# A change to a kernel

A Trainium2 kernel in raw Bass. Each change is traced through the code before it is run; then its result is given, and at the end why.

## The inputs

From the reference program:

~~~python
kernel_name = 'mk_macaron_d1_jaxref_r8_1a96ea'
~~~

The reference program's inputs, by name, type and shape:

~~~text
L0_attn_x: float32 [2, 1024, 128]
L0_attn_W_dkv: float32 [128, 32]
L0_attn_W_uk: float32 [32, 512]
L0_attn_W_uv: float32 [32, 512]
L0_attn_W_dq: float32 [128, 64]
L0_attn_W_uq: float32 [64, 512]
L0_attn_W_qr: float32 [64, 256]
L0_attn_W_kr: float32 [128, 32]
L0_attn_W_out: float32 [512, 128]
L0_attn_idx_wq: float32 [128, 256]
L0_attn_idx_wk: float32 [128, 64]
L0_attn_idx_w: float32 [4]
L0_attn_raw_delta: float32 [16]
L0_ffn_w_qkv: float32 [128, 384]
L0_ffn_w_o: float32 [128, 128]
L0_ffn_g1: float32 [128]
L0_ffn_b1: float32 [128]
L0_ffn_wg: float32 [128, 8]
L0_ffn_w1: float32 [8, 128, 512]
L0_ffn_bb1: float32 [8, 512]
L0_ffn_w2: float32 [8, 512, 128]
L0_ffn_bb2: float32 [8, 128]
L0_ffn_g2: float32 [128]
L0_ffn_b2: float32 [128]
~~~

## The kernel

This version passes the check below. Parts that the changes do not touch are left out, as marked.

~~~python
from contextlib import ExitStack
import numpy as np
import concourse.bass as bass
from concourse import mybir
F32 = mybir.dt.float32
BF16 = mybir.dt.bfloat16
U32 = mybir.dt.uint32
ALU = mybir.AluOpType
ACT = mybir.ActivationFunctionType
AX_X = mybir.AxisListType.X
P = 128
B, L, D = 2, 1024, 128
TOK = B * L
NT = TOK // P
TB = L // P
BANK = 512
NG = TOK // BANK
H, HD = 16, 8
PAIRS = B * H // 2
E, F = 8, 512
# ... lines 21 to 32 stand in the diff
NSEL = KTS - LW
HALF = DR // 2
BT = 16
NB = L // BT
GB = BT // 4
LP = L + P - BT
ROWKV = DC + 2 * DR
# ... lines 40 to 49 stand in the diff
    q, k = np.arange(P)[:, None], np.arange(P)[None, :]
    sel = LW + np.arange(NSEL)[None, :]
    override = sel > q
    g, h, t = (a.reshape(-1, 1) for a in np.meshgrid(np.arange(GB), np.arange(NH), np.arange(4), indexing="ij"))
# ... lines 54 to 86 left out
        at[n] = (off, v.shape[1])
        off += v.shape[1]
    return at, off
def build(nc, ins, const_ap, rot_ap, out):
# ... lines 91 to 98 stand in the diff
            return ctx.enter_context(nc.sbuf_tensor(name, shape, dt))
        def sem(name):
            return ctx.enter_context(nc.semaphore(name))
        bank = [ctx.enter_context(nc.psum_tensor(f"bank{i}", [P, BANK], F32)) for i in range(8)]
# ... lines 103 to 106 left out
        ident = cst("ident")
# ... lines 108 to 120 left out
        neghalf = sb("neghalf", [P, NT])
# ... lines 122 to 144 left out
        views = {}
        def view(part, shape, dt=F32, rows=P):
            n = int(np.prod(shape)) * (2 if dt == BF16 else 4) // 4
            off = views.get(part, 0)
            views[part] = off + n
            assert off + n <= ARENA // 4, (part, off + n)
            v = arena[0:rows, off:off + n]
            v = v if dt == F32 else v.bitcast(dt)
            if len(shape) == 1:
                return v
# ... lines 155 to 167 stand in the diff
        maxrest = view("ffn", (2, TB))
        MB = view("ffn", (TB, P), BF16)
# ... lines 170 to 177 stand in the diff
        KL = view("sel", (B, LP), rows=96)
        KVS = view("sel", (NT, ROWKV))
        G = [view("sel", (GB, ROWKV)) for i in range(4)]
        QS = [view("sel", (P,), rows=96) for i in range(2)]
        GTS = [view("sel", (GB, P), rows=ROWKV) for i in range(2)]
        PRD = view("sel", (GB, 2 * DR))
        SM = [view("sel", (2 * P,)) for i in range(2)]
        PB = [view("sel", (2 * P,)) for i in range(2)]
# ... lines 186 to 192 stand in the diff
        best = view("sel", (4, 8))
        bidx = view("sel", (4, 8)).bitcast(U32)
        bidf = view("sel", (2, NSEL))
        views["sel2"] = views["sel"]
        QI = view("sel", (2, TOK))
        KI = view("sel", (TOK,))
# ... lines 199 to 203 left out
        MU, MUS, QT, T1, QRD, QRL = ATTf[:, 0:L], ATTf[:, L:], HNf[:, 0:L], HNf[:, L:], XNf[:, 0:L], XNf[:, L:]
        lg = sb("lg", [P, NT, E])
        pr = sb("pr", [P, NT, E])
        top8 = sb("top8", [P, NT, 8])
        idx8 = sb("idx8", [P, NT, 8], U32)
        idxf = sb("idxf", [P, NT, 2])
# ... lines 210 to 215 stand in the diff
        var_ready, rstd_ready = sem("var_ready"), sem("rstd_ready")
        xn_ready, h_ready = sem("xn_ready"), sem("h_ready")
# ... lines 218 to 227 stand in the diff
        a_done, gelu_done, y_done, acc_done = (sem(n) for n in ("a_done", "gelu_done", "y_done", "acc_done"))
        ew_loaded = [sem(f"ew_loaded{i}") for i in range(2)]
        x_ready = sem("x_ready")
        stored = sem("stored")
        raw_loaded, uqk_turned, uqk_ready, prep_done, prep_ready = (sem(n) for n in ("raw_loaded", "uqk_turned", "uqk_ready", "prep_done", "prep_ready"))
        delta_loaded, sig_ready, ang_ready, trig_ready, rot_sel_ready = (sem(n) for n in ("delta_loaded", "sig_ready", "ang_ready", "trig_ready", "rot_sel_ready"))
        qi_done, qi_ready, ki_done, ki_ready = (sem(n) for n in ("qi_done", "qi_ready", "ki_done", "ki_ready"))
        kv_done, kv_log, kv_ready, kv_stored, kv_padded = (sem(n) for n in ("kv_done", "kv_log", "kv_ready", "kv_stored", "kv_padded"))
        si_done, relu_done, sc_used, best_ready, i_turned, idx_ready = (sem(n) for n in ("si_done", "relu_done", "sc_used", "best_ready", "i_turned", "idx_ready"))
        rot_loaded, rot_ready, cq_done, cq_ready = (sem(n) for n in ("rot_loaded", "rot_ready", "cq_done", "cq_ready"))
        kt_done, kt_log, kt_mu, kt_c, kl_ready = (sem(n) for n in ("kt_done", "kt_log", "kt_mu", "kt_c", "kl_ready"))
        qt_done, qt_ready, mu_done, mu_log, mu_ready, qr_ready = (sem(n) for n in ("qt_done", "qt_ready", "mu_done", "mu_log", "mu_ready", "qr_ready"))
        q_placed = sem("q_placed")
        vw_loaded = [sem(f"vw_loaded{i}") for i in range(4)]
        gathered = [sem(f"gathered{i}") for i in range(4)]
        staged = sem("staged")
        qs_ready, rot_done, gt_done, gts_ready, s_done, sm_ready = (sem(n) for n in ("qs_ready", "rot_done", "gt_done", "gts_ready", "s_done", "sm_ready"))
# ... lines 245 to 259 stand in the diff
        def sp_expert(sp, c, e, buf):
            if not isinstance(e, int) or c or e >= 2:
                sp.wait_ge(y_done, Y0 + NG * E * c + NG * (e - 1))
            w1e = w1_d[e] if isinstance(e, int) else w1_d[bass.ds(e, 1)].rearrange("a d f -> (a d) f")
            w2e = w2_d[e] if isinstance(e, int) else w2_d[bass.ds(e, 1)].rearrange("a p c d -> p (a c) d")
            sp.dma_start(W1[buf], w1e).then_inc(ew_loaded[buf], 16)
            sp.dma_start(W2[buf], w2e).then_inc(ew_loaded[buf], 16)
        def sp_ffn(sp, c):
            if c:
# ... lines 269 to 290 stand in the diff
        def sp_sel(sp):
            sp.wait_ge(x_ready, 1)
            for dst, src in ((RAW[0:DCQ, 0:NH * DH], attn["W_uq"]), (RAW[0:DC, NH * DH:2 * NH * DH], attn["W_uk"]),
                             (RAW[0:DC, 2 * NH * DH:3 * NH * DH], attn["W_uv"])):
                sp.dma_start(dst, src).then_inc(raw_loaded, 16)
            sp.wait_ge(kv_ready, 4)
            for b in range(B):
                base = b * LP
                sp.dma_start(kv_rows[base + LW:base + LW + L].rearrange("(t p) n -> p t n", p=P),
                             KVS[:, b * TB:(b + 1) * TB, :]).then_inc(kv_stored, 16)
                sp.dma_start(kv_rows[base:base + LW], KVS[0:LW, b * TB, :]).then_inc(kv_stored, 16)
                tail = LP - LW - L
                sp.dma_start(kv_rows[base + LW + L:base + LP], KVS[0:tail, b * TB, :]).then_inc(kv_stored, 16)
# ... lines 304 to 306 left out
            for n in range(2 * B):
                g, b = n // B, n % B
                for src, row, ready in ((QT, 0, qt_ready), (QRD, DC, qr_ready), (QRL, DC + DR, qr_ready)):
                    sp.wait_ge(ready, 2 * (n + 1))
                    for h in range(4):
                        sp.dma_start(QALL[row:row + DC, 4 * g + h, b * L:(b + 1) * L], src[h * DC:(h + 1) * DC, :]).then_inc(q_placed, 16)
            sp.wait_ge(kv_stored, 16 * 3 * B)
            with sp.Fori(0, B) as b:
                with sp.Fori(0, NB // 4) as i:
                    for k in range(4):
                        sp.wait_ge(ob_done, C0 + b * NB + i * 4 + k - 3)
                        sp.dma_start(VW[k], kv_rows[bass.ds(b * LP + i * (4 * BT) + k * BT, P), 0:DC]).then_inc(vw_loaded[k], 16)
        def pool_rstd(pool, n):
            pool.wait_ge(var_ready, n + 1)
            pool.tensor_tensor(rstd[:, :], vareps[:, :], neghalf[:, :], ALU.pow).then_inc(rstd_ready, 1)
        def pool_fill(pool, c):
            pool.memset(VA[:, :, :, :, HD:STRIP], 0.0)
# ... lines 324 to 388 stand in the diff
                r = (2 * s + hf) * STRIP
# ... lines 390 to 418 stand in the diff
            for n in range(8):
                if n % 2 == 0:
                    pe.wait_ge(xt_ready, NG * n_turn + n // 2 + 1)
# ... lines 422 to 425 left out
            for g in range(NG):
                for t in range(4):
                    m = pe.matmul(bank[g][:, t * P:(t + 1) * P], XT[:, (4 * g + t) * P:(4 * g + t + 1) * P],
                                  w_qkv[:, 2 * D:3 * D], start=True, stop=True)
# ... lines 430 to 445 stand in the diff
                    m = pe.transpose(bank[gq][:, t * P:(t + 1) * P], ATT[:, 4 * gq + t, :], ident)
                m.then_inc(turned, 1)
            for gq in range(NG):
# ... lines 449 to 463 left out
            for gq in range(NG):
                pe.wait_ge(wt_ready, NG * c + gq + 1)
                for t in range(4):
                    m = pe.matmul(bank[4 + gq][:, t * P:(t + 1) * P], WT[:, (4 * gq + t) * P:(4 * gq + t + 1) * P],
                                  bb2[:, :], start=True, stop=True)
                m.then_inc(b2_done, 1)
            pe.wait_ge(acc0_ready, NG * (c + 1))
# ... lines 471 to 476 stand in the diff
                if tb < NG:
                    for f in range(FC):
                        n = E * NG * FC * c + e * (NG * FC) + tb * FC + f
                        pe.wait_ge(gelu_done, GELU0 + n - 3)
                        pe.matmul(bank[f][:, :], W1[buf][:, f * P:(f + 1) * P], XT[:, tb * BANK:(tb + 1) * BANK],
                                  start=True, stop=True).then_inc(a_done, 1)
                if tb >= 1:
                    u = E * NG * c + e * NG + tb - 1
                    pe.wait_ge(gelu_done, GELU0 + (u + 1) * FC)
                    pe.wait_ge(acc_done, ACC0 + u - 1)
# ... lines 487 to 492 left out
        def pe_sel(pe):
# ... lines 494 to 528 left out
            for tile in range(NT):
                b, w = tile // TB, (tile % TB) * P + LW
                for h in range(NIH):
# ... lines 532 to 535 left out
                    for half in range((w + BANK - 1) // BANK):
                        lo, hi = half * BANK, min(w, (half + 1) * BANK)
# ... lines 538 to 544 left out
            pe.wait_ge(idx_ready, 4 * NT)
# ... lines 546 to 551 left out
            for n in range(2 * B):
                g, b = n // B, n % B
                for half in range(2):
# ... lines 555 to 558 left out
                    for sw in range(2):
                        if n >= 1:
                            pe.wait_ge(mu_ready, 4 * (n - 1) + 2 * half + sw + 1)
                        pe.matmul(bank[2 + 2 * half + sw][:, :], WQR[:, sw, g * P:(g + 1) * P], CQ[:, blk], start=True, stop=True)\
                          .then_inc(mu_done, 1)
            pe.wait_ge(mu_ready, 4 * 2 * B)
            pe.wait_ge(qt_ready, 2 * 2 * B)
            run_blocks(pe, pe_ahead, pe_block)
            pe.wait_ge(oa_ready, C0 + B * NB)
# ... lines 568 to 574 left out
        def pe_index(pe, tile):
            pe.wait_ge(best_ready, tile + 1)
            if tile >= 1:
                pe.wait_ge(idx_ready, 4 * tile)
            pe.transpose(bank[6][0:NSEL, 0:P], bidf[:, tile % 2, :], ident).then_inc(i_turned, 1)
# ... lines 580 to 593 left out
        def pe_local(pe, b, n, k):
            pe.wait_ge(qs_ready, n + 1)
            pe.wait_ge(sm_ready, C0 + n - 1)
            keys = KL.rearrange("p b t -> p (b t)")
            pe.matmul(bank[k % 2][:, 0:P], QS[k % 2], keys[:, bass.ds(n * BT + b * (LP - L), P)], start=True, stop=True)
        def pe_gt(pe, n, k):
            pe.wait_ge(rot_done, n + 1)
            pe.wait_ge(gts_ready, C0 + n - 1)
# ... lines 602 to 604 left out
        def pe_sel_scores(pe, n, k):
            pe.wait_ge(gts_ready, C0 + n + 1)
# ... lines 607 to 610 left out
        def pe_block(pe, b, n, k, early, ahead):
# ... lines 612 to 616 left out
            pe.wait_ge(pts_ready, C0 + n - 1)
# ... lines 618 to 623 left out
            pe.wait_ge(oa_ready, C0 + n - 1)
            pe.wait_ge(pts_ready, C0 + n + 1)
            o = bank[6 + k % 2]
            pe.matmul(o[0:DC, 0:P], VW[k], PTS[k % 2][:, 0:P], start=True, stop=True)
            for g in range(GB):
                m = pe.matmul(o[0:DC, g * STRIP:(g + 1) * STRIP], G[k][:, g, 0:DC], PTS[k % 2][:, P + g * STRIP:P + (g + 1) * STRIP],
                              start=False, stop=True, skip_group_check=True)
            m.then_inc(ob_done, 1)
        def visit16(n, k):
            return n * 4 + (16 - 4 * k)
        def act_turn(act, n):
# ... lines 635 to 660 stand in the diff
            for n in range(9):
                if n < 8:
                    act.wait_ge(qk_done, 8 * c + n + 1)
                    blk = slice((n // 2) * BANK, (n // 2 + 1) * BANK)
                    act.activation((qparts, kparts)[n % 2][:, 0, blk], bank[4 + n % 4][:, :], ACT.Copy).then_inc(p1_done, 1)
                if n >= 1:
# ... lines 667 to 669 left out
                    act.activation((qparts, kparts)[m % 2][:, 1, blk], rest[:, m % 2, :], ACT.Copy).then_inc(p2_done, 1)
            for g in range(NG):
                act.wait_ge(v_done, NG * c + g + 1)
                b, t0 = 4 * g // TB, 4 * g % TB
                for t in range(4):
# ... lines 675 to 688 stand in the diff
            act.activation(lg[:, :, :], lg[:, :, :], ACT.Exp).then_inc(eg_ready, 1)
            for gq in range(NG):
                act.wait_ge(w8_turned, NG * c + gq + 1)
                act.activation(WT[:, gq * BANK:(gq + 1) * BANK], bank[gq][0:E, :], ACT.Copy).then_inc(wt_ready, 1)
# ... lines 693 to 699 left out
        def act_expert(act, c, e, buf):
            act.activation(bias1[buf][:, :], bb1[:, :, :].rearrange("p e f -> p (e f)")[:, bass.ds(e * FC, FC)], ACT.Copy)
            act.drain()
            for tb in range(NG):
                u = E * NG * c + e * NG + tb
                act.wait_ge(y_done, Y0 + u - 1)
                for f in range(FC):
                    act.wait_ge(a_done, u * FC + f + 1)
                    act.activation(H1[tb % 2][:, f, :], bank[f][:, :], ACT.Gelu_apprx_tanh,
                                   bias=bias1[buf][:, f:f + 1]).then_inc(gelu_done, 1)
        def act_log(act, dst, src, done):
# ... lines 711 to 714 left out
            act.activation(dst, dst, ACT.Ln, bias=1.0).then_inc(done, 1)
        def act_sel(act):
            act_turn(act, 3)
            act.wait_ge(uqk_turned, 1)
            act.activation(UQT[:, :, :].rearrange("p a b -> p (a b)"), bank[4][:, 0:NH // 2 * DCQ], ACT.Copy).then_inc(uqk_ready, 1)
            act.activation(UKT[:, :, :].rearrange("p a b -> p (a b)"), bank[5][:, 0:NH // 2 * DC], ACT.Copy).then_inc(uqk_ready, 1)
            act.activation(UVT[:, :, :].rearrange("p a b -> p (a b)"), bank[5][:, NH // 2 * DC:NH * DC], ACT.Copy).then_inc(uqk_ready, 1)
            act.wait_ge(prep_done, 1)
            for k in range(2):
                act.activation(AQ[:, :].rearrange("p (j s c) -> p s j c", s=2, c=DC)[:, k],
                               bank[6 + k][0:DCQ, 0:NH // 2 * DC].rearrange("p (j c) -> p j c", c=DC), ACT.Copy).then_inc(prep_ready, 1)
            for k in range(2):
                act.activation(MO[:, :, :].rearrange("p (j s) d -> p s j d", s=2)[:, k],
                               bank[4 + k][0:DC, :].rearrange("p (j d) -> p j d", d=D), ACT.Copy).then_inc(prep_ready, 1)
            for n in range(8):
                act.wait_ge(qi_done, n + 1)
                act.activation(QI[:, n % 2, (n // 2) * BANK:(n // 2 + 1) * BANK], bank[n][:, :], ACT.Copy).then_inc(qi_ready, 1)
            for q in range(4):
                act.wait_ge(kv_done, q + 1)
                src = bank[4 + q][:, :].rearrange("p (t n) -> p t n", n=P)[:, :, 0:2 * DR]
                act_log(act, KVS[:, 4 * q:4 * q + 4, DC:ROWKV], src, kv_log)
            act.wait_ge(delta_loaded, 16 * 9)
            act.activation(delta_row[:, 1, 0:HALF], delta_row[:, 0, 0:HALF], ACT.Exp, scale=-1.0).then_inc(sig_ready, 1)
            act.activation(delta_col[:, 1:2], delta_col[:, 0:1], ACT.Exp, scale=-1.0).then_inc(sig_ready, 1)
# ... lines 739 to 741 left out
            for tile in range(NT):
                w = (tile % TB) * P + LW
                for h in range(NIH):
# ... lines 745 to 748 left out
                    for half in range((w + BANK - 1) // BANK):
                        lo, hi = half * BANK, min(w, (half + 1) * BANK)
# ... lines 751 to 755 left out
            for n in range(4):
                act.wait_ge(cq_done, n + 1)
                act.activation(CQ[:, n * BANK:(n + 1) * BANK], bank[n][0:DCQ, :], ACT.Copy).then_inc(cq_ready, 1)
            for n in range(4):
# ... lines 760 to 762 left out
                act.activation(KL[0:DC, b, LW + t:LW + t + BANK], bank[4 + n][2 * DR:ROWKV, :], ACT.Copy).then_inc(kt_c, 1)
# ... lines 764 to 766 left out
            for n in range(2 * B):
                for half in range(2):
                    act.wait_ge(qt_done, 2 * n + half + 1)
                    if n >= 1 and half == 0:
                        act.wait_ge(q_placed, 16 * 12 * n)
                    act.activation(QT[:, half * BANK:(half + 1) * BANK], bank[half][:, :], ACT.Copy).then_inc(qt_ready, 1)
                    for sw in range(2):
                        act.wait_ge(mu_done, 4 * n + 2 * half + sw + 1)
# ... lines 775 to 777 left out
            act.wait_ge(q_placed, 16 * 12 * 2 * B)
            run_blocks(act, act_ahead, act_block)
        def act_index(act, tile):
            act.wait_ge(i_turned, tile + 1)
            src = bank[6][0:NSEL, 0:P].rearrange("p (g t) -> p t g", t=4)
            for t in range(4):
                act.activation(IDX[t * NSEL:(t + 1) * NSEL, tile * (P // 4):(tile + 1) * (P // 4)], src[:, t, :], ACT.Copy).then_inc(idx_ready, 1)
        def act_ahead(act, b, n, k):
            act_gt(act, n, k)
        def act_gt(act, n, k):
            act.wait_ge(s_done, C0 + n - 1)
            act.wait_ge(gt_done, n + 1)
            act.activation(GTS[k % 2][0:DC + DR].rearrange("p g n -> p (g n)"), bank[2 + k % 2][0:DC + DR, :], ACT.Copy).then_inc(gts_ready, 1)
        def act_block(act, b, n, k, early, ahead):
            act.wait_ge(tp_done, C0 + n - 1)
            act.wait_ge(sm_ready, C0 + n + 1)
            c = col[:, k % 2, :]
            act.activation(PB[k % 2], SM[k % 2], ACT.Exp, scale=SCALE2, bias=c[:, 1:2], accum_out=c[:, 2:3]).then_inc(pb_exp, 1)
            if ahead:
                act_gt(act, n + 1, (k + 1) % 4)
        def dve_norm(dve, src, dst, n, done, per):
# ... lines 799 to 804 left out
            dve.tensor_scalar(vareps[:, :], mv[:, :, 1], FFN_EPS, None, ALU.add).then_inc(var_ready, 1)
            dve.wait_ge(rstd_ready, n + 1)
            for t in range(NT):
# ... lines 808 to 824 stand in the diff
            dve.drain()
# ... lines 826 to 840 stand in the diff
            att = ATT[:, :, :].rearrange("p t d -> p (t d)")[:, b * L:(b + 1) * L].rearrange("p (h t d) -> p h t d", h=2, d=D)
            for s in range(2):
# ... lines 843 to 855 stand in the diff
                dve.drain()
                dve.wait_ge(y_done, Y0 + u + 1)
                for t in range(4):
                    tile = 4 * tb + t
                    m = dve.scalar_tensor_tensor(ACC[:, tile, :], bank[4 + tb % 2][:, t * P:(t + 1) * P],
                                                 W8[:, tile, bass.ds(e, 1)], ACC[:, tile, :], ALU.mult, ALU.add)
# ... lines 862 to 870 left out
        def dve_ffn(dve, c):
            ln = (0, 4)[c]
            dve_norm(dve, X, XN, ln, xn_ready, 4)
            for n in range(9):
                if n < 8:
# ... lines 876 to 880 left out
                    dve.tensor_tensor(rest[:, n % 2, :], bank[4 + n % 4][:, :], (qparts, kparts)[n % 2][:, 0, blk], ALU.subtract)\
                       .then_inc(r1_done, 1)
                if n >= 1:
                    m = n - 1
                    blk = slice((m // 2) * BANK, (m // 2 + 1) * BANK)
# ... lines 886 to 903 stand in the diff
                                  bank[4 + gq][:, :].rearrange("p (t d) -> p t d", d=D), ALU.add)
            dve.drain()
            dve_norm(dve, XN, HN, ln + 1, None, 4)
            affine(dve, HN, 0, h_ready)
            dve.wait_ge(gate_done, c + 1)
            gate = bank[4][:, 0:NT * E].rearrange("p (t e) -> p t e", e=E)
# ... lines 910 to 953 left out
            dve.scalar_tensor_tensor(X[:, :, :], XN[:, :, :], 0.5, X[:, :, :], ALU.mult, ALU.add).then_inc(x_ready, 1)
            dve.drain()
        def dve_sel(dve):
# ... lines 957 to 961 left out
            for q in range(4):
                dve.wait_ge(kv_log, q + 1)
                src = bank[4 + q][:, :].rearrange("p (t n) -> p t n", n=P)
                rows = KVS[:, 4 * q:4 * q + 4, :]
# ... lines 966 to 1086 left out
        def dve_queries(dve, n, k):
            src = QALL[:, :, bass.ds(n * BT, BT)].rearrange("p h (g t) -> p g h t", t=4)
            dve.wait_ge(s_done, C0 + n - 1)
            dve.tensor_scalar(QS[k % 2].rearrange("p (g h t) -> p g h t", g=GB, h=NH), src, 1.0, None, ALU.mult).then_inc(qs_ready, 1)
        def dve_attended(dve, n, k):
            dst = OA[:, :, bass.ds(n * BT, BT)].rearrange("p h (g t) -> p g h t", t=4)
# ... lines 1093 to 1104 left out
        def dve_block(dve, b, n, k, early, ahead):
# ... lines 1106 to 1119 left out
            dve.wait_ge(pb_exp, C0 + n + 1)
# ... lines 1121 to 1123 left out
            dve.wait_ge(ob_done, C0 + n - 1)
            dve.wait_ge(tp_done, C0 + n + 1)
# ... lines 1126 to 1129 left out
        def _(sp):
# ... lines 1131 to 1138 left out
        def _(pool):
            pool.memset(neghalf[:, :], -0.5)
            pool.memset(spare[:, 0:1], 0.0).then_inc(setup_done, 1)
# ... lines 1142 to 1150 left out
        def _(pe):
# ... lines 1152 to 1158 left out
        def _(act):
            act.dma_start(const[:, :], const_ap).then_inc(const_loaded, 16)
            for dst, src in ((w_qkv[:, :], ffn["w_qkv"]), (w_o[:, :], ffn["w_o"]), (wg[:, :], ffn["wg"]),
# ... lines 1162 to 1164 left out
                act.dma_start(dst, src).then_inc(w_loaded, 16)
            act.dma_start(bb1[:, :, :], ffn["bb1"].rearrange("e (f p) -> p e f", p=P), allow_slow_non_contiguous=True).then_inc(w_loaded, 16)
            for dst, src in ((WKV[:, 0:DR], attn["W_kr"]), (WKV[:, DR:DR + HALF], attn["W_kr"][:, HALF:]),
# ... lines 1168 to 1171 left out
                act.dma_start(dst, src).then_inc(sel_w_loaded, 16)
# ... lines 1173 to 1180 left out
            act.activation(spare[:, 1:2], spare[:, 0:1], ACT.Copy).then_inc(exp_done, EXP0)
            act.activation(spare[:, 2:3], spare[:, 0:1], ACT.Copy).then_inc(gelu_done, GELU0)
# ... lines 1183 to 1186 left out
        def _(dve):
            dve.wait_ge(const_loaded, 16)
            dve.wait_ge(w_loaded, 16 * 9)
            dve.wait_ge(setup_done, 1)
            dve.tensor_copy(ident_b[:, :], ident)
            dve.tensor_copy(mask_qk[:, :], cst("mask_qk"))
# ... lines 1193 to 1198 stand in the diff
            dve.memset(spare[:, 9:10], 0.0).then_inc(max_done, MAX0)
            for x in range(8):
                m = (s_done, sm_ready, gts_ready, pb_exp, tp_done, pts_ready, ob_done, oa_ready)[x]
                dve.memset(spare[:, 10 + x:11 + x], 0.0).then_inc(m, C0)
# ... lines 1203 to 1229 left out
~~~

## The check

Each version is built for the chip and then run in the instruction-level simulator with its race detector on. The run must end, and the outputs must be finite and agree with the reference within bounds. A version can fail by a data race, a semaphore race, a deadlock, NaN or inf, wrong values, a read of memory that it has not written, or a refusal by the build. The simulator fills memory that was never written with NaN and refuses most reads of bytes that still belong to an earlier tile.

## Change 1, to the kernel above

~~~diff
--- before.py
+++ after.py
@@ -21,12 +21,12 @@
 FC = F // P
 FFN_EPS = 1e-5
 NEG = -1.0e30
-PARTS_Q = (0, 0, 0, 1, 1, 1, 2, 2, 2)
-PARTS_K = (0, 1, 2, 0, 1, 2, 0, 1, 2)
-NPROD = len(PARTS_Q)
+NPROD = 3 * 3
 STRIP = 32
+ROWS = NPROD * HD
+MAXROW = 96
 MAXROWS = 3
-ROWS = MAXROWS + NPROD * HD
+RING = 4
 NH, DH, DC, DCQ, DR = 8, 64, 32, 64, 32
 NIH = 4
 LW, KTS = 64, 96
@@ -40,10 +40,12 @@
 SCALE2 = float((DH + DR) ** -0.5)
 PT_RING = 8
 S_RING = 3
-PAIR_LOOPS = ((0, TB // 2), (1, TB // 2 - 1))
 UNITS1 = [(s, t, hf) for t in range(TB) for s in range(2) for hf in range(2) if hf * BANK < (t + 1) * P]
 UNITS2 = [(s, kc, hf) for kc in range(TB) for hf in range(2) for s in range(2) if (hf + 1) * BANK > kc * P]
 N1, N2 = len(UNITS1), len(UNITS2)
+MAX_AT = 5
+ROW_LOADS = 16 * (2 * 2 * 3 + 1)
+EARLY = N1 // 2
 ARENA = 136 * 1024
 def constants():
     f = np.float32
@@ -91,8 +93,8 @@
     at, width = const_layout()
     ffn = {n[7:]: a for n, a in ins.items() if n.startswith("L0_ffn_")}
     attn = {n[8:]: a for n, a in ins.items() if n.startswith("L0_attn_")}
-    q_rows = nc.dram_tensor("q_rows", (PAIRS, 2, NPROD * HD, L), BF16, kind="Internal").ap()
-    k_rows = nc.dram_tensor("k_rows", (PAIRS, 2, NPROD * HD, L), BF16, kind="Internal").ap()
+    q_rows = nc.dram_tensor("q_rows", (PAIRS, 2, HD, 3, L), BF16, kind="Internal").ap()
+    k_rows = nc.dram_tensor("k_rows", (PAIRS, 2, HD, 3, L), BF16, kind="Internal").ap()
     kv_rows = nc.dram_tensor("kv_rows", (B * LP, ROWKV), F32, kind="Internal").ap()
     with ExitStack() as ctx:
         def sb(name, shape, dt=F32):
@@ -155,13 +157,17 @@
             names = "abcd"[:len(shape)]
             sizes = {x: m for x, m in zip(names, shape)}
             return v.rearrange(f"p ({' '.join(names)}) -> p {' '.join(names)}", **sizes)
+        views["experts"] = views.get("ffn", 0)
         qparts = view("ffn", (3, TOK), BF16)
         kparts = view("ffn", (3, TOK), BF16)
+        H1 = [view("experts", (FC, BANK)) for i in range(2)]
+        WT = view("experts", (TOK,), rows=E)
+        assert views["experts"] <= views["ffn"]
         rest = view("ffn", (2, BANK))
         VA = view("ffn", (PAIRS, 2, TB, STRIP))
-        QB = [[view("ffn", (L,), BF16) for h in range(2)] for i in range(2)]
-        KB = [[view("ffn", (L,), BF16) for h in range(2)] for i in range(2)]
-        VS = [view("ffn", (2, TB, STRIP)) for i in range(2)]
+        QB = [[view("ffn", (L,), BF16) for h in range(2)] for i in range(RING)]
+        KB = [[view("ffn", (L,), BF16) for h in range(2)] for i in range(RING)]
+        VS = [view("ffn", (2, TB, STRIP)) for i in range(RING)]
         OT = view("ffn", (BANK,))
         PT = [view("ffn", (BANK,)) for i in range(PT_RING)]
         rowmax = view("ffn", (2, 2, TB))
@@ -170,8 +176,6 @@
         rsum = view("ffn", (2, 2, 4))
         W1 = [view("ffn", (F,)) for i in range(2)]
         W2 = [view("ffn", (FC, D)) for i in range(2)]
-        H1 = [view("ffn", (FC, BANK)) for i in range(2)]
-        WT = view("ffn", (TOK,), rows=E)
         QALL = view("sel", (NH, TOK), rows=96)
         OA = QALL[0:DC]
         RAW = QALL.rearrange("p h t -> p (h t)")
@@ -186,7 +190,6 @@
         PTS = [view("sel", (2 * P,)) for i in range(2)]
         VW = [view("sel", (DC,)) for i in range(4)]
         IDX = view("sel", (NT * P // 4,)).bitcast(U32)
-        IB = [view("sel", (GB,)).bitcast(U32) for i in range(4)]
         col = view("sel", (2, 4))
         SC = view("sel", (L,))
         RL = [view("sel", (L,)) for i in range(2)]
@@ -210,6 +213,8 @@
         g16 = sb("g16", [P, 4, NT])
         oh = sb("oh", [P, 2, NT, E])
         W8 = sb("W8", [P, NT, E])
+        IB = [sb(f"IB{i}", [P, P // 4], U32) for i in range(2)]
+        turn = sb("turn", [P, 2, P // BT])
         spare = sb("spare", [P, 20])
         x_loaded, const_loaded, w_loaded, sel_w_loaded = (sem(n) for n in ("x_loaded", "const_loaded", "w_loaded", "sel_w_loaded"))
         setup_done, filled = sem("setup_done"), sem("filled")
@@ -218,10 +223,9 @@
         turned, xt_ready = sem("turned"), sem("xt_ready")
         qk_done, p1_done, r1_done, p2_done, p3_done = (sem(n) for n in ("qk_done", "p1_done", "r1_done", "p2_done", "p3_done"))
         v_done, va_ready = sem("v_done"), sem("va_ready")
-        rows_spilled = sem("rows_spilled")
-        rows_loaded = [sem(f"rows_loaded{i}") for i in range(2)]
-        cleared, s1_done, max_done, mb_ready, mt_done = (sem(n) for n in ("cleared", "s1_done", "max_done", "mb_ready", "mt_done"))
-        maxrow0, maxrow1 = sem("maxrow0"), sem("maxrow1")
+        rows_spilled = [sem(f"rows_spilled{b}") for b in range(B)]
+        rows_loaded = [sem(f"rows_loaded{i}") for i in range(RING)]
+        s1_done, max_done, mb_ready, mt_done, maxrow_ready = (sem(n) for n in ("s1_done", "max_done", "mb_ready", "mt_done", "maxrow_ready"))
         st_done, exp_done, pv_done, ot_ready, o_turned, att_done = (sem(n) for n in ("st_done", "exp_done", "pv_done", "ot_ready", "o_turned", "att_done"))
         o_done, r_done, gate_done, lg_ready, eg_ready, w8_ready = (sem(n) for n in ("o_done", "r_done", "gate_done", "lg_ready", "eg_ready", "w8_ready"))
         w8_turned, wt_ready, b2_done, acc0_ready = (sem(n) for n in ("w8_turned", "wt_ready", "b2_done", "acc0_ready"))
@@ -245,15 +249,19 @@
         pb_exp, pn_ready, tp_done, pts_ready, ob_done, oa_ready = (sem(n) for n in ("pb_exp", "pn_ready", "tp_done", "pts_ready", "ob_done", "oa_ready"))
         mix_done = sem("mix_done")
         C0 = 4
-        EXP0, PV0, ATT0, GELU0, Y0, ACC0, MAX0, OTURN0 = S_RING, 2 * TB, 1, 4, 2, 2, S_RING, 1
+        EXP0, PV0, ATT0, GELU0, Y0, ACC0, MAX0, OTURN0, OT0 = S_RING, 2 * TB, 2, 4, 2, 2, S_RING, 1, 1
         block = ctx.enter_context(nc.Block())
         w1_d, w2_d = ffn["w1"], ffn["w2"].rearrange("e (c p) d -> e p c d", p=P)
-        def sp_rows(sp, g, it, buf):
-            sp.wait_ge(pv_done, PV0 + TB * (g + it - 1))
+        def sp_rows(sp, c, it, buf):
+            g = PAIRS * c
+            if not isinstance(it, int) or c:
+                sp.wait_ge(pv_done, PV0 + TB * (g + it - RING + 1))
             for s in range(2):
-                for dst, src in ((QB, q_rows), (KB, k_rows)):
-                    sp.dma_start(dst[buf][s][MAXROWS:ROWS, :], src[bass.ds(it, 1), s].rearrange("a r t -> (a r) t")
-                                 if not isinstance(it, int) else src[it, s]).then_inc(rows_loaded[buf], 16)
+                for dst, src, axis in ((QB, q_rows, 1), (KB, k_rows, 0)):
+                    rows = src[it:it + 1, s] if isinstance(it, int) else src[bass.ds(it, 1), s]
+                    rows = rows.rearrange("a d r t -> r (a d) t").unsqueeze(axis).broadcast_to([3, 3, HD, L])
+                    for i in range(3):
+                        sp.dma_start(dst[buf][s][i * 3 * HD:(i + 1) * 3 * HD, :], rows[i]).then_inc(rows_loaded[buf], 16)
             va = VA[:, :, :, :, :].rearrange("p a s k d -> p (a s k d)")
             n = 2 * TB * STRIP
             sp.dma_start(VS[buf][:, :, :, :].rearrange("p s k d -> p (s k d)"), va[:, bass.ds(it * n, n)]).then_inc(rows_loaded[buf], 16)
@@ -269,22 +277,20 @@
                 sp.wait_ge(x_ready, 2)
             sp_expert(sp, c, 0, 0)
             sp_expert(sp, c, 1, 1)
-            sp.wait_ge(p3_done, 8 * (c + 1))
-            for src, pick, dst in ((qparts, PARTS_Q, q_rows), (kparts, PARTS_K, k_rows)):
-                for r, part in enumerate(pick):
-                    for b in range(B):
-                        d = dst[b * (PAIRS // B):(b + 1) * (PAIRS // B), :, r * HD:(r + 1) * HD, :]
-                        sp.dma_start(d.rearrange("j s d t -> (j s) d t"), src[:, part, b * L:(b + 1) * L])\
-                          .then_inc(rows_spilled, 16)
-            sp.wait_ge(rows_spilled, 2 * NPROD * B * 16 * (c + 1))
+            for b in range(B):
+                sp.wait_ge(p3_done, 8 * c + 8 // B * (b + 1))
+                for src, dst in ((qparts, q_rows), (kparts, k_rows)):
+                    sp.dma_start(dst[b * (PAIRS // B):(b + 1) * (PAIRS // B)].rearrange("j s d r t -> (j s d) r t"),
+                                 src[:, :, b * L:(b + 1) * L]).then_inc(rows_spilled[b], 16)
+            sp.wait_ge(rows_spilled[0], 2 * 16 * (c + 1))
             sp.wait_ge(va_ready, NG * (c + 1))
             sp.wait_ge(filled, c + 1)
-            g = PAIRS * c
-            sp_rows(sp, g, 0, 0)
-            sp_rows(sp, g, 1, 1)
-            with sp.Fori(1, PAIRS // 2) as i:
-                sp_rows(sp, g, i * 2, 0)
-                sp_rows(sp, g, i * 2 + 1, 1)
+            for k in range(RING):
+                sp_rows(sp, c, k, k)
+            sp.wait_ge(rows_spilled[1], 2 * 16 * (c + 1))
+            with sp.Fori(1, PAIRS // RING) as i:
+                for k in range(RING):
+                    sp_rows(sp, c, i * RING + k, k)
             with sp.Fori(1, E // 2) as i:
                 sp_expert(sp, c, i * 2, 0)
                 sp_expert(sp, c, i * 2 + 1, 1)
@@ -324,65 +330,74 @@
             pool.drain()
             pool.memset(VA[:, :, :, :, HD:HD + 1], 1.0)
             pool.memset(MB[:, :, :], 0.0)
-            for buf in range(2):
+            for buf in range(RING):
                 for s in range(2):
-                    m = pool.memset(KB[buf][s][0:MAXROWS, :], 1.0)
+                    pool.drain()
+                    pool.memset(QB[buf][s][64:MAXROW, :], 0.0)
+                    pool.memset(KB[buf][s][64:MAXROW, :], 0.0)
+                    pool.drain()
+                    pool.memset(KB[buf][s][MAXROW:MAXROW + MAXROWS, :], 1.0)
             pool.drain()
             pool.memset(spare[:, 3:4], float(c)).then_inc(filled, 1)
         def pool_sel(pool):
             pool_rstd(pool, 3)
             pool.wait_ge(kv_stored, 16 * 3 * B)
-            with pool.Fori(0, NT) as i:
-                for k in range(P // BT):
-                    buf = k % 4
-                    pool.wait_ge(ob_done, C0 + i * (P // BT) + k - 3)
-                    if k == 0:
-                        pool.wait_ge(idx_ready, 4 * (i + 1))
-                    pool.tensor_copy(IB[buf], IDX[:, bass.ds(i * (P // 4) + k * GB, GB)]).then_inc(staged, 1)
+            with pool.Fori(0, NT // 2) as i:
+                for half in range(2):
+                    pool.wait_ge(idx_ready, 8 * i + 4 * (half + 1))
+                    pool.tensor_copy(IB[half][:, :], IDX[:, bass.ds((2 * i + half) * (P // 4), P // 4)]).then_inc(staged, 1)
                     pool.drain()
-                    for g in range(GB):
-                        pool.indirect_dma_start(G[buf][:, g, :], None, kv_rows, bass.IndirectOffsetOnAxis(ap=IB[buf][:, g:g + 1], axis=0))\
-                            .then_inc(gathered[buf], 16)
+                    for k in range(P // BT):
+                        pool.wait_ge(ob_done, C0 + i * (2 * P // BT) + half * (P // BT) + k - 3)
+                        pool.tensor_tensor(turn[:, half, k:k + 1], neghalf[:, 0:1], neghalf[:, 0:1], ALU.add)
+                        for g in range(GB):
+                            pool.indirect_dma_start(G[k % 4][:, g, :], None, kv_rows,
+                                                    bass.IndirectOffsetOnAxis(ap=IB[half][:, k * GB + g:k * GB + g + 1], axis=0))\
+                                .then_inc(gathered[k % 4], 16)
         def pe_turn(pe, tile, n, ready, base):
             for g in range(NG):
                 pe.wait_ge(ready, base + g + 1)
                 for t in range(4):
                     m = pe.transpose(bank[g][:, t * P:(t + 1) * P], tile(4 * g + t), ident)
                 m.then_inc(turned, 1)
-        def pe_pass1(pe, g, it, buf, u, visit):
+        def pe_pass1(pe, c, it, buf, u, visit):
             s, qt, hf = UNITS1[u]
+            n = PAIRS * c + it
             if u == 0:
-                pe.wait_ge(rows_loaded[buf], 80 * (g // 2 + visit + 1))
-                pe.wait_ge(cleared, 2 * (g + it + 1))
-            pe.wait_ge(max_done, MAX0 + N1 * (g + it) + u + 1 - S_RING)
+                pe.wait_ge(rows_loaded[buf], ROW_LOADS * (PAIRS // RING * c + visit + 1))
+            pe.wait_ge(max_done, MAX0 + N1 * n + u + 1 - S_RING)
             lo, hi = hf * BANK, min((qt + 1) * P, (hf + 1) * BANK)
             o = bank[u % S_RING]
             m = pe.matmul(o[:, 0:hi - lo], QB[buf][s][0:ROWS, qt * P:(qt + 1) * P], KB[buf][s][0:ROWS, lo:hi], start=True, stop=True)
             if hi == (qt + 1) * P:
                 m = pe.matmul(o[:, hi - lo - P:hi - lo], ident_b[:, :], mask_qk[:, :], start=False, stop=True, skip_group_check=True)
             m.then_inc(s1_done, 1)
-        def pe_maxrows(pe, g, it):
-            pe.wait_ge(mb_ready, g + it + 1)
+        def pe_maxrows(pe, c, it):
+            n = PAIRS * c + it
+            pe.wait_ge(att_done, ATT0 + n - 1)
+            pe.wait_ge(mb_ready, n + 1)
             mt = bank[7][:, :].bitcast(BF16)
             for qt in range(TB):
                 m = pe.transpose(mt[:, qt * P:(qt + 1) * P], MB[:, qt, :], ident_b[:, :])
             m.then_inc(mt_done, 1)
-        def pe_scores(pe, g, it, buf, w):
+        def pe_scores(pe, c, it, buf, w):
             s, kc, hf = UNITS2[w]
-            if w < 2:
-                pe.wait_ge((maxrow0, maxrow1)[s], g + it + 1)
-            pe.wait_ge(exp_done, EXP0 + N2 * (g + it) + w + 1 - S_RING)
+            n = PAIRS * c + it
+            if w == 0:
+                pe.wait_ge(maxrow_ready, 2 * n + 2)
+            pe.wait_ge(exp_done, EXP0 + N2 * n + w + 1 - S_RING)
             lo, hi = max(kc * P, hf * BANK), (hf + 1) * BANK
-            o = bank[S_RING + w % S_RING]
-            m = pe.matmul(o[:, 0:hi - lo], KB[buf][s][0:ROWS, kc * P:(kc + 1) * P], QB[buf][s][0:ROWS, lo:hi], start=True, stop=True)
+            o, rows = bank[S_RING + w % S_RING], MAXROW + MAXROWS
+            m = pe.matmul(o[:, 0:hi - lo], KB[buf][s][0:rows, kc * P:(kc + 1) * P], QB[buf][s][0:rows, lo:hi], start=True, stop=True)
             if lo == kc * P:
                 m = pe.matmul(o[:, 0:P], ident_b[:, :], mask_kq[:, :], start=False, stop=True, skip_group_check=True)
             m.then_inc(st_done, 1)
-        def pe_values(pe, g, it, buf, kc):
+        def pe_values(pe, c, it, buf, kc):
             units = [w for w in range(N2) if UNITS2[w][1] == kc]
+            n = PAIRS * c + it
             if kc == 0:
-                pe.wait_ge(att_done, ATT0 + g + it)
-            pe.wait_ge(exp_done, EXP0 + N2 * (g + it) + units[-1] + 1)
+                pe.wait_ge(ot_ready, OT0 + n)
+            pe.wait_ge(exp_done, EXP0 + N2 * n + units[-1] + 1)
             for w in units:
                 s, _, hf = UNITS2[w]
                 lo = max(kc * P, hf * BANK)
@@ -390,29 +405,33 @@
                 m = pe.matmul(bank[6][r:r + STRIP, lo - hf * BANK:BANK], VS[buf][:, s, kc, :],
                               PT[w % PT_RING][:, 0:(hf + 1) * BANK - lo], start=(kc == 0), stop=True, skip_group_check=True)
             m.then_inc(pv_done, 1)
-        def pe_outputs(pe, g, it):
-            pe.wait_ge(ot_ready, g + it + 1)
+        def pe_outputs(pe, c, it):
+            pe.wait_ge(ot_ready, OT0 + PAIRS * c + it + 1)
             for t in range(4):
-                m = pe.transpose(bank[6][:, t * P:(t + 1) * P], OT[:, t * P:(t + 1) * P], ident)
+                m = pe.transpose(bank[7][:, t * P:(t + 1) * P], OT[:, t * P:(t + 1) * P], ident)
             m.then_inc(o_turned, 1)
-        LEAD = 1
-        PER_TILE = 4
-        def pe_step(pe, g, b, it, buf, ahead, visit):
-            u = 0
-            for kc in range(TB + 1):
-                todo = [u + k for k in range(PER_TILE) if u + k < N1] if ahead and kc >= LEAD else []
-                u += len(todo)
+        def ahead_units(left):
+            return [(1, u) for u in range(EARLY, N1) if left >= 1] + [(2, u) for u in range(EARLY) if left >= 2]
+        def pe_step(pe, c, b, it, buf, left, visit):
+            todo = ahead_units(left)
+            def ahead(n):
+                for _ in range(min(n, len(todo))):
+                    a, u = todo.pop(0)
+                    pe_pass1(pe, c, it + a, (buf + a) % RING, u, visit + (buf + a) // RING)
+            for kc in range(1, TB + 1):
                 for w in [w for w in range(N2) if UNITS2[w][1] == kc]:
-                    pe_scores(pe, g, it, buf, w)
-                    if todo:
-                        pe_pass1(pe, g, it + 1, 1 - buf, todo.pop(0), visit + buf)
-                for k in todo:
-                    pe_pass1(pe, g, it + 1, 1 - buf, k, visit + buf)
-                if kc == TB and ahead:
-                    pe_maxrows(pe, g, it + 1)
-                if kc >= 1:
-                    pe_values(pe, g, it, buf, kc - 1)
-            pe_outputs(pe, g, it)
+                    pe_scores(pe, c, it, buf, w)
+                    ahead(1)
+                if kc == MAX_AT and left >= 1:
+                    pe_maxrows(pe, c, it + 1)
+                pe_values(pe, c, it, buf, kc - 1)
+            if left >= 1:
+                pe_first_scores(pe, c, it + 1, (buf + 1) % RING, ahead)
+            pe_outputs(pe, c, it)
+        def pe_first_scores(pe, c, it, buf, ahead):
+            for w in [w for w in range(N2) if UNITS2[w][1] == 0]:
+                pe_scores(pe, c, it, buf, w)
+                ahead(1)
         def pe_ffn(pe, c):
             n_turn = (0, 4)[c]
             pe_turn(pe, lambda t: XN[:, t, :], n_turn, xn_ready, NG * 2 * c)
@@ -430,16 +449,13 @@
                 m.then_inc(v_done, 1)
             pe.wait_ge(va_ready, NG * (c + 1))
             pe.wait_ge(r1_done, 8 * (c + 1))
-            g = PAIRS * c
             for u in range(N1):
-                pe_pass1(pe, g, 0, 0, u, 0)
-            pe_maxrows(pe, g, 0)
-            for b, n in PAIR_LOOPS:
-                with pe.Fori(0, n) as i:
-                    pe_step(pe, g, b, i * 2 + b * TB, 0, True, i + b * TB // 2)
-                    pe_step(pe, g, b, i * 2 + b * TB + 1, 1, True, i + b * TB // 2)
-            pe_step(pe, g, B - 1, PAIRS - 2, 0, True, PAIRS // 2 - 1)
-            pe_step(pe, g, B - 1, PAIRS - 1, 1, False, PAIRS // 2 - 1)
+                pe_pass1(pe, c, 0, 0, u, 0)
+            for u in range(EARLY):
+                pe_pass1(pe, c, 1, 1, u, 0)
+            pe_maxrows(pe, c, 0)
+            pe_first_scores(pe, c, 0, 0, lambda n: None)
+            run_steps(pe, pe_step, c)
             pe.wait_ge(att_done, ATT0 + PAIRS * (c + 1))
             for gq in range(NG):
                 for t in range(4):
@@ -471,6 +487,15 @@
             with pe.Fori(0, E // 2) as i:
                 pe_expert(pe, c, i * 2, 0, i)
                 pe_expert(pe, c, i * 2 + 1, 1, i)
+        def run_steps(eng, step, c):
+            per = PAIRS // B // RING
+            for b in range(B):
+                n = per - (b == B - 1)
+                with eng.Fori(0, n) as i:
+                    for k in range(RING):
+                        step(eng, c, b, i * RING + b * (PAIRS // B) + k, k, PAIRS, i + b * per)
+            for k in range(RING):
+                step(eng, c, B - 1, PAIRS - RING + k, k, RING - 1 - k, B * per - 1)
         def pe_expert(pe, c, e, buf, visit):
             pe.wait_ge(ew_loaded[buf], 32 * (E // 2 * c + 1 + visit))
             for tb in range(NG + 1):
@@ -635,26 +660,34 @@
             for g in range(NG):
                 act.wait_ge(turned, NG * n + g + 1)
                 act.activation(XT[:, g * BANK:(g + 1) * BANK], bank[g][:, :], ACT.Copy).then_inc(xt_ready, 1)
-        def act_exps(act, g, it, w):
-            act.wait_ge(st_done, N2 * (g + it) + w + 1)
-            k = UNITS2[w - PT_RING][1]
-            act.wait_ge(pv_done, PV0 + TB * (g + it) + k + 1 - (TB if w < PT_RING else 0))
-            s, kc, hf = UNITS2[w]
-            n = (hf + 1) * BANK - max(kc * P, hf * BANK)
-            act.activation(PT[w % PT_RING][:, 0:n], bank[S_RING + w % S_RING][:, 0:n], ACT.Exp, scale=float(HD) ** -0.5)\
-               .then_inc(exp_done, 1)
-        def act_maxrow(act, g, it, buf):
-            act.wait_ge(mt_done, g + it + 1)
-            act.activation(QB[buf][1][0:MAXROWS, :], bank[7][:, :].bitcast(BF16)[STRIP:STRIP + MAXROWS, :], ACT.Copy)\
-               .then_inc(maxrow1, 1)
-        def act_step(act, g, b, it, buf, ahead):
+        def act_exps(act, c, it, kcs):
+            n = PAIRS * c + it
             for w in range(N2):
-                act_exps(act, g, it, w)
-            if ahead:
-                act_maxrow(act, g, it + 1, 1 - buf)
-            act.wait_ge(pv_done, PV0 + TB * (g + it + 1))
-            act.wait_ge(o_turned, OTURN0 + g + it)
+                s, kc, hf = UNITS2[w]
+                if kc not in kcs:
+                    continue
+                act.wait_ge(st_done, N2 * n + w + 1)
+                k = UNITS2[w - PT_RING][1]
+                act.wait_ge(pv_done, PV0 + TB * n + k + 1 - (TB if w < PT_RING else 0))
+                m = (hf + 1) * BANK - max(kc * P, hf * BANK)
+                act.activation(PT[w % PT_RING][:, 0:m], bank[S_RING + w % S_RING][:, 0:m], ACT.Exp, scale=float(HD) ** -0.5)\
+                   .then_inc(exp_done, 1)
+        def act_maxrows(act, c, it, buf):
+            act.wait_ge(mt_done, PAIRS * c + it + 1)
+            for s in range(2):
+                act.activation(QB[buf][s][MAXROW:MAXROW + MAXROWS, :],
+                               bank[7][:, :].bitcast(BF16)[s * STRIP:s * STRIP + MAXROWS, :], ACT.Copy).then_inc(maxrow_ready, 1)
+        def act_step(act, c, b, it, buf, left, visit):
+            act_exps(act, c, it, range(1, MAX_AT + 1))
+            if left >= 1:
+                act_maxrows(act, c, it + 1, (buf + 1) % RING)
+            act_exps(act, c, it, range(MAX_AT + 1, TB))
+            n = PAIRS * c + it
+            act.wait_ge(pv_done, PV0 + TB * (n + 1))
+            act.wait_ge(o_turned, OTURN0 + n)
             act.activation(OT[:, :], bank[6][:, :], ACT.Copy).then_inc(ot_ready, 1)
+            if left >= 1:
+                act_exps(act, c, it + 1, (0,))
         def act_ffn(act, c):
             n_turn = (0, 4)[c]
             act_turn(act, n_turn)
@@ -675,14 +708,9 @@
                     dst = VA[:, b * (PAIRS // B):(b + 1) * (PAIRS // B), :, t0 + t, 0:HD].rearrange("p a s d -> p (a s) d")
                     m = act.activation(dst, bank[g][:, t * P:(t + 1) * P].rearrange("p (h d) -> p h d", d=HD), ACT.Copy)
                 m.then_inc(va_ready, 1)
-            g = PAIRS * c
-            act_maxrow(act, g, 0, 0)
-            for b, n in PAIR_LOOPS:
-                with act.Fori(0, n) as i:
-                    act_step(act, g, b, i * 2 + b * TB, 0, True)
-                    act_step(act, g, b, i * 2 + b * TB + 1, 1, True)
-            act_step(act, g, B - 1, PAIRS - 2, 0, True)
-            act_step(act, g, B - 1, PAIRS - 1, 1, False)
+            act_maxrows(act, c, 0, 0)
+            act_exps(act, c, 0, (0,))
+            run_steps(act, act_step, c)
             act_turn(act, n_turn + 1)
             act_turn(act, n_turn + 2)
             act.wait_ge(lg_ready, c + 1)
@@ -808,17 +836,20 @@
                 m = dve.tensor_scalar(dst[:, t, :], src[:, t, :], mv[:, t, 0:1], rstd[:, t:t + 1], ALU.subtract, ALU.mult)
                 if done is not None and t % 4 == 3:
                     m.then_inc(done, 1)
-        def dve_max(dve, g, it, u):
+        def dve_max(dve, c, it, u):
             s, qt, hf = UNITS1[u]
-            dve.wait_ge(s1_done, N1 * (g + it) + u + 1)
+            dve.wait_ge(s1_done, N1 * (PAIRS * c + it) + u + 1)
             n = min((qt + 1) * P - hf * BANK, BANK)
             dve.tensor_reduce(rowmax[:, hf, s, qt:qt + 1], bank[u % S_RING][:, 0:n], AX_X, ALU.max).then_inc(max_done, 1)
-        def dve_maxrows(dve, g, it, buf):
+        def dve_maxrows(dve, c, it):
             parts = [MB[:, :, 0:2 * STRIP].rearrange("p t (s r) -> p s t r", s=2)[:, :, :, r] for r in range(MAXROWS)]
             top = rowmax[:, 0, :, :]
+            n = PAIRS * c + it
             dve.drain()
             dve.tensor_tensor(rowmax[:, 0, :, 4:], rowmax[:, 0, :, 4:], rowmax[:, 1, :, 4:], ALU.max)
             dve.drain()
+            if not isinstance(n, int) or n:
+                dve.wait_ge(mt_done, n)
             dve.tensor_scalar(parts[0], top, -1.0, None, ALU.mult)
             dve.drain()
             dve.scalar_tensor_tensor(maxrest[:, :, :], top, -1.0, parts[0], ALU.mult, ALU.subtract)
@@ -826,15 +857,9 @@
             dve.tensor_copy(parts[1], maxrest[:, :, :])
             dve.drain()
             dve.tensor_tensor(parts[2], maxrest[:, :, :], parts[1], ALU.subtract).then_inc(mb_ready, 1)
-            dve.wait_ge(mt_done, g + it + 1)
-            dve.tensor_copy(QB[buf][0][0:MAXROWS, :], bank[7][:, :].bitcast(BF16)[0:MAXROWS, :]).then_inc(maxrow0, 1)
-        def dve_clear(dve, g, it, buf):
-            dve.wait_ge(pv_done, PV0 + TB * (g + it - 1))
-            for s in range(2):
-                dve.memset(QB[buf][s][0:MAXROWS, :], 0.0).then_inc(cleared, 1)
-        def dve_outputs(dve, g, b, it):
-            dve.wait_ge(o_turned, OTURN0 + g + it + 1)
-            o = bank[6][:, :].rearrange("p (t s h d) -> p s h t d", t=4, s=2, h=2)
+        def dve_outputs(dve, c, b, it):
+            dve.wait_ge(o_turned, OTURN0 + PAIRS * c + it + 1)
+            o = bank[7][:, :].rearrange("p (t s h d) -> p s h t d", t=4, s=2, h=2)
             for s in range(2):
                 dve.reciprocal(rsum[:, s, :, :], o[:, s, :, :, HD])
             dve.drain()
@@ -843,13 +868,13 @@
                 m = dve.tensor_tensor(att[:, :, :, bass.ds((it - b * TB) * (2 * HD) + s * HD, HD)], o[:, s, :, :, 0:HD],
                                       rsum[:, s, :, :].unsqueeze(3).broadcast_to([P, 2, 4, HD]), ALU.mult)
             m.then_inc(att_done, 1)
-        def dve_step(dve, g, b, it, buf, ahead):
-            if ahead:
-                dve_clear(dve, g, it + 1, 1 - buf)
-                for u in range(N1):
-                    dve_max(dve, g, it + 1, u)
-                dve_maxrows(dve, g, it + 1, 1 - buf)
-            dve_outputs(dve, g, b, it)
+        def dve_step(dve, c, b, it, buf, left, visit):
+            todo = ahead_units(left)
+            for a, u in todo:
+                dve_max(dve, c, it + a, u)
+                if (a, u) == (1, N1 - 1):
+                    dve_maxrows(dve, c, it + 1)
+            dve_outputs(dve, c, b, it)
         def dve_expert(dve, c, e):
             for tb in range(NG):
                 u = E * NG * c + e * NG + tb
@@ -886,18 +911,13 @@
                     dve.wait_ge(p2_done, 8 * c + m + 1)
                     p = (qparts, kparts)[m % 2]
                     dve.tensor_tensor(p[:, 2, blk], rest[:, m % 2, :], p[:, 1, blk], ALU.subtract).then_inc(p3_done, 1)
-            g = PAIRS * c
             dve.wait_ge(filled, c + 1)
-            dve_clear(dve, g, 0, 0)
             for u in range(N1):
-                dve_max(dve, g, 0, u)
-            dve_maxrows(dve, g, 0, 0)
-            for b, n in PAIR_LOOPS:
-                with dve.Fori(0, n) as i:
-                    dve_step(dve, g, b, i * 2 + b * TB, 0, True)
-                    dve_step(dve, g, b, i * 2 + b * TB + 1, 1, True)
-            dve_step(dve, g, B - 1, PAIRS - 2, 0, True)
-            dve_step(dve, g, B - 1, PAIRS - 1, 1, False)
+                dve_max(dve, c, 0, u)
+            dve_maxrows(dve, c, 0)
+            for u in range(EARLY):
+                dve_max(dve, c, 1, u)
+            run_steps(dve, dve_step, c)
             for gq in range(NG):
                 dve.wait_ge(o_done, NG * c + gq + 1)
                 dve.tensor_tensor(XN[:, 4 * gq:4 * gq + 4, :], XN[:, 4 * gq:4 * gq + 4, :],
@@ -1193,6 +1213,7 @@
             dve.tensor_copy(mask_kq[:, :], cst("mask_kq")).then_inc(setup_done, 1)
             dve.memset(spare[:, 4:5], 0.0).then_inc(pv_done, PV0)
             dve.memset(spare[:, 5:6], 0.0).then_inc(o_turned, OTURN0)
+            dve.memset(spare[:, 18:19], 0.0).then_inc(ot_ready, OT0)
             dve.memset(spare[:, 6:7], 0.0).then_inc(att_done, ATT0)
             dve.memset(spare[:, 7:8], 0.0).then_inc(y_done, Y0)
             dve.memset(spare[:, 8:9], 0.0).then_inc(acc_done, ACC0)
~~~

### Trace

1. The diff, hunk by hunk.
- Constants: ROWS 75 to 72, MAXROW=96, RING=4, EARLY, MAX_AT, ROW_LOADS.
- `q_rows`/`k_rows`: three parts instead of nine products.
- Arena: H1 and WT now alias qparts/kparts; QB, KB and VS become rings of four; IB leaves the arena; `turn` is new.
- Semaphores: `rows_spilled` per batch, four `rows_loaded`, one `maxrow_ready`; `cleared` is gone; ATT0=2, OT0=1.
- SP: spill per batch, broadcast row loads.
- Pool: zeroes rows 64:96, ones in K rows 96:99; gather indices staged per tile.
- PE, ACT, DVE: pass 1 runs up to two pairs ahead, kc=0 scores one pair ahead; outputs turn through bank 7; ACT writes both max rows.
- DVE init increments `ot_ready`.

2. Space in 4-byte words. qparts 3072 and kparts 3072 give 6144. H1 is 2*2048 and WT 2048, also 6144, so `assert views["experts"] <= views["ffn"]` holds by equality. Then rest 1024, VA 8192, QB+KB 8192, VS 2048, OT 512, PT 4096, rowmax/maxrest/MB/rsum 576, W1+W2 2048: 32832 in all. The limit is 34816. The new tensors outside the arena take 256+64 bytes per partition.

3. Can H1 or WT overwrite parts still being spilled? SP waits `rows_spilled[1]` before it issues loads for pairs 4 to 15. PE waits those loads, and ACT reaches WT and H1 only after PE's later results. That chain orders the write after the spill.

4. Spill. p3 units m=0..3 cover token blocks 0 and 1, which is batch 0. The wait `8 * c + 8 // B * (b + 1)` is 4, then 8. DVE waited p1 and p2 before each p3, so all parts are ready. Two DMAs give 32 per batch and c, matching `2 * 16 * (c + 1)`. Pairs 0..3 lie in batch 0.

5. Row layout. For Q, `unsqueeze(1)` makes rows[i] part i three times; for K, `unsqueeze(0)` makes rows[i] parts 0,1,2. Rows 24i+8j+d hold q part i against k part j, as the old PARTS tables did. Destination [24,L] against source [3,8,L] differs in rank. Is that refused? The old spill paired [128,L] SBUF with an unmergeable (16,8,L) DRAM pattern and was built, so an equal element count in that form is accepted; the lowering is the builder's and not visible. The DMA count is 12+1, and 16*13=208=ROW_LOADS.

6. Ring of four. Load `it` waits pv_done 16+8(g+it-3), which is pair it-4 complete. c=0 pairs 0..3 need no wait. For c=1, k=3 asks 144, and c=0 ended at 16+128=144. PE waits 208*(4c+visit+1) at u=0. Pair 1 waits with visit 0 in the prologue. At step it=2, pair 4 gives buf (2+2)%4=0 and visit 0+1. Final steps use visit 3 and pairs 12..15, left 3,2,1,0. Each u=0 unit is met exactly once per pair.

7. Rows 72..98. Scores read 0:99. Pool writes 64:96 zero in both operands and K 96:99 one; a drain precedes `filled`, and SP waits `filled` before its DMAs write rows 64..71. ACT writes Q 96:99 for both s; PE waits `maxrow_ready` 2n+2. Pass 1 reads only 0:72, so the removed clear is not needed. Start partitions 64 and 96 are quadrant starts. ACT's write for pair n follows earlier pv_done waits covering pair n-4's scores.

8. Pass 1 order. N1=24, EARLY=12. PE issues pair 0 u0..23, pair 1 u0..11, then per step (1,12..23),(2,0..11). DVE reduces in the same order; 24 divides by three, so the banks and MAX0 waits match. rowmax for pair it+2 is written after `dve_maxrows` has read and drained pair it+1. MB waits mt_done >= n, the prior transpose. Per step PE has 20 scores in kc 1..7 and 4 in the first scores, so all 24 units leave the list. By kc=3 twelve units are issued, so mb_ready can arrive before MAX_AT=5. With left=1, the twelve are also gone by kc=3.

9. Could ACT and PE block each other? ACT does exps w=4..19, max rows, 20..23, the OT copy, then the next pair's 0..3. PE at kc=5 issues w=18,19, needing exps through 16, then max rows; ACT gets there without later PE work. Exp 8 needs values(0), issued at kc=1, before PE's score 11 needs exp 8. At the end, score w=3 of pair it+1 needs its exp 0. That needs the OT copy, which needs values(7), already issued, and the outputs of pair it-1, from the preceding step. No cycle. PT slots repeat on 24%8=0.

10. Bank 7 is shared by max-row transposes (PE write, ACT read) and output transposes (PE write, DVE read). Max rows of pair n wait att_done 2+n-1, exactly the outputs of pair n-2. Outputs of n-1 wait ot_ready n+1, which ACT increments after its max-row read of pair n. For n=0 the initial 2 exceeds 1; for n=16 it asks 17, and 18 is present.
Bank 6: values at kc=0 wait ot_ready 1+n, meaning the OT copy of pair n-1 has finished. OT is rewritten only after o_turned 1+n. Each (s,hf) has its own quadrant, so `start=(kc == 0)` clears only its own bits.
ot_ready has two sources, DVE's initial 1 and ACT. ACT's first increment depends on PE having passed >=1, so only DVE can meet that wait.

11. Pool gather. The tile is 2i+half and the index wait 8i+4(half+1) is 4(tile+1). Column k*4+g stays inside 32. ob_done asks C0+n-3, the block four earlier. Rewriting IB[half] at tile T follows waits in tile T-1 that cover all blocks of T-2, hence their gathers. Copy, then `pool.drain()`, precede the DMAs. `turn` is written in distinct columns and not read in printed code; neghalf was written by Pool. `staged` has no printed waiter, though omitted lines might hold one.

12. The c=1 fill's wait before Pool writes the larger QB/KB area is left out; SP's arena loads are guarded by `x_ready` 2. Sel's RAW loads after x_ready 1 come after DVE's accumulation, hence after H1 and WT were read.

13. No fault was followed to a failure. The riskiest new access is bank 7's double use, closed by `pe.wait_ge(att_done, ATT0 + n - 1)` and the ot_ready wait in `pe_outputs`. Leftover risk sits in the broadcast DMA's form and the unseen Pool waits. The forecast is a pass.

Verdict before the run: it passes the check (chance of passing: 85 in 100).

### Result

The version failed with a data race.

~~~text
PsumBankConflict: PSUM bank conflict (core 0): PE WRITE(bank7) and the earlier DVE READ(bank7) both use PSUM bank 7, partitions 0-31, and nothing orders them: the earlier instruction is DVE instruction #607 and engine PE is only synchronized with DVE instructions through #603.
Prior Instruction I-13206 : DVE TensorTensor out=[dt.float32@ATT_set+1128:[[2048, 128], [128, 8], [1, 8]]] in=[dt.float32@bank7_set+64:[[512, 128], [32, 2], [128, 4], [1, 8]], dt.float32@arena_set+30776:[[34816, 128], [1, 8], [0, 8]]] op=AluOpType.mult  update:S[att_done]++1
Current Instruction I-3782 :  PE Matmult wait:S[ot_ready]>=17 out=[dt.float32@bank7_set:[[512, 128], [1, 128]]] in=[dt.float32@const_set:[[1193, 128], [1, 128]], dt.float32@arena_set+25600:[[34816, 128], [1, 128]]] start_tensor_calc=True stop_tensor_calc=True is_transpose=True tile_size=(128, 128) tile_position=(0, 0) 
~~~

## Trying a fix

The PE write waits for `ot_ready` >= 17. In `pe_outputs` that is OT0 + PAIRS * c + it + 1, so c=0, it=15: the output transposes of the last pair. The earlier DVE read is the s=1 multiply of `dve_outputs` (bank7 offset 64, updates `att_done`), for pair 14. Change 1 moved the outputs to bank 7, and `pe_outputs` waits only for ACT. For pairs 0 to 14 `pe_maxrows` of pair it+1 comes first in the same step and waits `att_done` >= ATT0 + it, which covers the outputs of it-1. Step 15 has left=0 and skips it. Trace step 10 did not test that end case. The repair must order every output transpose after the previous pair's DVE read; `pe_outputs` is where all pairs, in both c, pass.

~~~diff
--- before.py
+++ after.py
@@ -407,4 +407,5 @@
             m.then_inc(pv_done, 1)
         def pe_outputs(pe, c, it):
+            pe.wait_ge(att_done, ATT0 + PAIRS * c + it)
             pe.wait_ge(ot_ready, OT0 + PAIRS * c + it + 1)
             for t in range(4):
~~~

Pair 15 now waits for `att_done` >= 17, which is the initial 2 plus 15 finished pairs, 0 to 14. Pair 0 asks for 2, already given. The DVE finishes pair 14 from transposes and pass-1 units issued in PE's earlier step, so no cycle arises; for other pairs the wait repeats one already met. No memory or count changes. What remains is a fault hidden behind this one, in the second feed-forward pass or the new gather. Chance of passing: 85 in 100.

The patched version passed the check.

The run confirms that the one added wait ends the reported conflict and that the check reports no fault hidden behind it; the patched version was not run on a chip. The patch cures the fault: PE is now ordered behind the DVE read, in both passes. In steps with `left >= 1` the wait repeats one already met, so the only order it adds is in the last step of each pass, and no part of the change is given up.

## Why change 1 failed

The Trainium skill's PSUM page decides the case: PE and DVE have to be ordered on one bank and quadrant, whatever the addresses. Before the change, `pe_values` waited `ATT0 + g + it` on `att_done` at kc=0 in every step, the last included; the change put `ot_ready` in its place. If the two accesses overlap in time, a chip raises a collision and can return wrong data. Here the columns are the same too, so a DVE read that comes after the write would take pair 15's outputs for pair 14's.

The trace in hindsight. Step 10 checked max rows against outputs ("exactly the outputs of pair n-2") and outputs against ACT's max-row read ("Outputs of n-1 wait ot_ready n+1"). It never checked DVE's read of one pair's outputs against PE's next output transposes.

Step 6 had already written the final steps as "left 3,2,1,0". Putting left=0 into `pe_step` would have left `pe_outputs` with the `ot_ready` wait alone, and `act_step` has no `att_done` wait. The diff also showed `att_done` being replaced by `ot_ready` in `pe_values`, a removed wait that the trace did not follow.

Step 13 then named bank 7 as the riskiest access and falsely called it closed by two waits: the last step skips the one on `att_done`, and the one on `ot_ready` does not cover the DVE's read. The counts in steps 2, 6 and 8 hold.

To carry over. When a change moves a PSUM result to another bank and replaces the wait that guarded it, list each reader against the next writer of the new bank, and redo the list for the final trip, where conditional work and its waits drop out.
